# A change to a kernel

A Trainium2 kernel in raw Bass. Each change is traced through the code before it is run; then its result is given, and at the end why.

## The inputs

The reference program's inputs, by name, type and shape:

~~~text
L0_attn_a_hidden_states: float32 [2, 2048, 256]
L0_attn_a_Wq: float32 [256, 256]
L0_attn_a_Wk: float32 [256, 256]
L0_attn_a_Wv: float32 [256, 256]
L0_attn_a_Wc: float32 [256, 256]
L0_attn_a_terrace_mix: float32 [64]
L0_attn_a_index_decays: float32 [16, 64]
L0_attn_a_mega_decays: float32 [16]
L0_attn_b_w_gate: float32 [256, 4]
L0_attn_b_w_q: float32 [256, 128]
L0_attn_b_w_k: float32 [4, 256, 128]
L0_attn_b_w_v: float32 [4, 256, 256]
L0_attn_b_w_gk1: float32 [4, 256, 16]
L0_attn_b_w_gk2: float32 [4, 16, 128]
L0_attn_b_b_gk: float32 [4, 128]
L0_attn_b_w_ks: float32 [256, 128]
L0_attn_b_w_vs: float32 [256, 256]
L0_attn_b_w_gk1s: float32 [256, 16]
L0_attn_b_w_gk2s: float32 [16, 128]
L0_attn_b_b_gks: float32 [128]
L0_attn_b_w_g: float32 [256, 256]
L0_attn_b_w_o: float32 [256, 256]
L0_attn_b_norm_w: float32 [64]
L0_ffn_gate_w: float32 [16, 256]
L0_ffn_w_gate: float32 [16, 256, 128]
L0_ffn_w_up: float32 [16, 256, 128]
L0_ffn_w_down: float32 [16, 128, 256]
L0_ffn_ws_gate: float32 [256, 128]
L0_ffn_ws_up: float32 [256, 128]
L0_ffn_ws_down: float32 [128, 256]
~~~

## The kernel

This version passes the check below. Parts that the changes do not touch are left out, as marked.

~~~python
import numpy as np
import concourse.bass as bass
from concourse import mybir
from contextlib import ExitStack
F32 = mybir.dt.float32
BF16 = mybir.dt.bfloat16
U32 = mybir.dt.uint32
ALU = mybir.AluOpType
ACT = mybir.ActivationFunctionType
AX = mybir.AxisListType
ds = bass.ds
P = 128
B, L, D = 2, 2048, 256
T = B * L
KC = D // P
NT = L // P
LN_EPS = 1e-5
H, DH, SEG = 16, 16, 64
R = L // SEG
HH = H // 2
NOISE_EPS = 1e-5
MASKED = 1.0e30
CW = 512
EV = DH + 1
SCALE = float(DH) ** -0.5
Q_PARTS = ((0, 3), (0, 2), (0, 1))
K_REPS = (3, 2, 1)
SLOTS = 6
class Mem:
# ... lines 30 to 33 left out
    def sb(self, name, shape, dt=F32):
        return self.ctx.enter_context(self.nc.sbuf_tensor(self.tag + name, shape, dt))
    def ps(self, name, shape, dt=F32):
        return self.ctx.enter_context(self.nc.psum_tensor(self.tag + name, shape, dt))
# ... lines 38 to 48 left out
def make_identity(pool, ident, made):
    pool.memset(ident[:, :], 0.0).then_inc(made, 1)
# ... lines 51 to 53 left out
def phase_project(nc, x, wq, wk, wv, q_parts, k_parts, q_full, k_tok, v_tok, terrace_mix, index_decays, mega_decays,
                  tw, eid, decay, stream, sq, sk, kh, vh, vs,
                  ident, identb, mask):
    with ExitStack() as ctx:
        m = Mem(nc, ctx, "pj_")
        G = 4
        W = G * P
# ... lines 61 to 63 left out
        TW = SEG + P
# ... lines 65 to 74 left out
        part = m.sb("part", [P, 2, 4, 3, W], BF16)
# ... lines 76 to 97 left out
        def _(sp):
# ... lines 99 to 108 left out
            for u in range(2):
                sp.dma_start(tmix[u * SEG:(u + 1) * SEG, :], terrace_mix).then_inc(cin, 16)
                sp.dma_start(dec[u * SEG:(u + 1) * SEG, :], index_decays).then_inc(cin, 16)
            sp.dma_start(lam_raw[:, :], mega_decays.to_broadcast([R, H])).then_inc(cin, 16)
            for n in range(NS):
                b, st, u = n // NSB, n % NSB, n % 2
                if n == NSB + 1:
# ... lines 116 to 119 left out
                    for lo, hi in Q_PARTS:
                        for p in range(lo, hi):
                            sp.dma_start(sq[slot * DH:(slot + 1) * DH, 0, :], q_parts[p, 0:DH, :]).then_inc(head_in, 16)
                            slot += 1
                if n == NSB + 2:
                    slot = 0
                    for p, reps in enumerate(K_REPS):
                        for _ in range(reps):
                            sp.dma_start(sk[slot * DH:(slot + 1) * DH, 0, :], k_parts[p, 0:DH, :]).then_inc(head_in, 16)
# ... lines 129 to 131 left out
                    sp.dma_start(vs[0:SEG, 0, EV:NT * EV], v_tok[0, SEG:P, 0:(NT - 1) * EV]).then_inc(head_in, 16)
                    sp.dma_start(vs[SEG:P, 0, :], v_tok[0, 0:SEG, :]).then_inc(head_in, 16)
                for i, j in enumerate(ORDER):
# ... lines 135 to 142 left out
                    sp.dma_start(dst[:, b * D + half:b * D + half + P, st * W:(st + 1) * W].rearrange("s p t -> p s t"),
                                 part[:, u, j, :, :]).then_inc(stored[b][u], 16)
# ... lines 145 to 153 left out
            for j in range(1, P // R):
                sp.dma_start(decay[j * R:(j + 1) * R, :, :], decay[0:R, :, :]).then_inc(spread, 16)
            sp.wait_ge(spread, 16 * (P // R - 1))
# ... lines 157 to 162 left out
        def _(pool):
            pool.memset(eps[:, :], LN_EPS).then_inc(made, 1)
            pool.memset(ident[:, :], 0.0).then_inc(made, 1)
# ... lines 166 to 169 left out
            pool.iota(gap_i[:, :], pattern=[[1, R]], base=-1, channel_multiplier=-1).then_inc(cmade, 1)
# ... lines 171 to 175 left out
            pool.memset(mask32[SEG:P, 0:SEG], MASKED).then_inc(made, 1)
            pool.wait_ge(made, 6)
            pool.tensor_copy(identb[:, :], ident[:, :]).then_inc(made, 1)
# ... lines 179 to 183 left out
            pool.memset(mask[:, 1, 0:SEG], MASKED).then_inc(made, 1)
# ... lines 185 to 187 left out
            for n in range(NS):
                u = n % 2
                for j in range(2):
                    pool.wait_ge(s_c0, 4 * n + j + 3)
                    pool.tensor_tensor(rest[:, u, j, :], full[:, u, j, :], part[:, u, j, 0, :], ALU.subtract).then_inc(g_r, 1)
                for j in range(2):
                    pool.wait_ge(s_c1, 4 * n + j + 3)
                    pool.tensor_tensor(part[:, u, j, 2, :], rest[:, u, j, :], part[:, u, j, 1, :], ALU.subtract).then_inc(g_p2, 1)
            pool.wait_ge(g_p2, 2 * NS)
            pool.wait_ge(cdone, 3 + H)
            pool.affine_select(out=decay[0:R, :, :], in_=decay[0:R, :, :], compare_op=ALU.is_gt, fill=0.0, base=0,
                               pattern=[[0, H], [1, R]], channel_multiplier=-1).then_inc(cut, 1)
        @block.vector
        def _(dve):
# ... lines 202 to 221 left out
            for n in range(NS):
# ... lines 223 to 225 left out
                for i, j in ((0, 2), (1, 3)):
                    dve.wait_ge(s_full, 4 * n + i + 1)
                    nc.vector.tensor_copy(part[:, u, j, 0, :], full[:, u, j, :]).then_inc(s_c0, 1)
# ... lines 229 to 232 left out
                for i, j in ((0, 2), (1, 3)):
                    dve.wait_ge(s_r, 2 * n + i + 1)
                    nc.vector.tensor_copy(part[:, u, j, 1, :], rest[:, u, j, :]).then_inc(s_c1, 1)
                for i, j in ((2, 0), (3, 1)):
                    dve.wait_ge(s_full, 4 * n + i + 1)
                    nc.vector.tensor_copy(part[:, u, j, 0, :], full[:, u, j, :]).then_inc(s_c0, 1)
# ... lines 239 to 244 left out
                for i, j in ((2, 0), (3, 1)):
                    dve.wait_ge(g_r, 2 * n + j + 1)
                    nc.vector.tensor_copy(part[:, u, j, 1, :], rest[:, u, j, :]).then_inc(s_c1, 1)
# ... lines 248 to 255 left out
        def _(act):
            act.wait_ge(made, 1)
            def deviation(n):
                act.wait_ge(s_var, (n + 1) * G)
                nc.scalar.activation(std[:, n, :], mv[:, n, :, 1], ACT.Sqrt, bias=eps[:, 0:1]).then_inc(s_std, 1)
            def normalise(n):
# ... lines 262 to 264 left out
                for t in range(G):
                    ins = nc.scalar.activation(hn[:, t, :], x_s[:, n, t, :], ACT.Identity, bias=nbias[:, n, t:t + 1],
                                               scale=rstd[:, n, t:t + 1])
                ins.then_inc(s_hn, 1)
            def keep_turned(n):
                for k in range(KC):
# ... lines 271 to 273 left out
                    nc.scalar.copy(hT[:, n % 2, k, :], p_T[k][:, :]).then_inc(s_hT, 1)
            def keep_full(n, i):
# ... lines 276 to 280 left out
                nc.scalar.activation(full[:, n % 2, j, :], p_qk[(4 * n + i) % 3][:, :], ACT.Copy,
                                     scale=-SCALE if j < 2 else 1.0).then_inc(s_full, 1)
            def keep_v(n, i):
# ... lines 284 to 287 left out
                nc.scalar.copy(vv[:, b, :, :].rearrange("p h (t e) -> p t h e", e=EV)[:, t0:t0 + 2, :, 0:DH],
                               p_v[:, :, :].rearrange("p t (h e) -> p t h e", h=H)).then_inc(s_vv, 1)
            def keep_k(n, i):
                b, t0 = n // NSB, n % NSB * G + 2 * i
                act.wait_ge(s_kT, 2 * n + i + 1)
                nc.scalar.copy(kk[:, b, :, :].rearrange("p h (t e) -> p t h e", e=DH)[:, t0:t0 + 2, :, :],
                               p_k[i][:, :, :].rearrange("p t (h e) -> p t h e", h=H)).then_inc(s_kk, 1)
# ... lines 295 to 316 left out
            for u in range(2):
                nc.scalar.activation(eid[u * SEG:(u + 1) * SEG, :, u], dec[u * SEG:(u + 1) * SEG, :],
                                     ACT.Exp).then_inc(cdone, 1)
            act.wait_ge(s_lam, 2)
            for h in range(H):
                nc.scalar.activation(decay[0:R, h, :], gap[:, :], ACT.Exp, scale=lam[:, h:h + 1]).then_inc(cdone, 1)
        @block.tensor
        def _(pe):
            pe.wait_ge(made, 3)
            def turn(n):
# ... lines 327 to 329 left out
                for k in range(KC):
                    for t in range(G):
                        ins = nc.tensor.transpose(p_T[k][:, t * P:(t + 1) * P], hn[:, t, k * P:(k + 1) * P], ident[:, :])
# ... lines 333 to 341 left out
            def values(n, i):
                if n or i:
                    pe.wait_ge(s_vv, 2 * n + i)
                for t in range(2):
                    at = (2 * i + t) * P
                    for k in range(KC):
                        ins = nc.tensor.matmul(p_v[:, t, :], hT[:, n % 2, k, at:at + P], wv_s[:, k, :], start=(k == 0),
                                               stop=(k == KC - 1))
                ins.then_inc(s_v, 1)
            def turn_keys(n, i):
# ... lines 352 to 354 left out
                for t in range(2):
                    at = (2 * i + t) * P
                    for half in range(2):
                        ins = nc.tensor.transpose(p_k[i][:, t, half * P:(half + 1) * P],
                                                  full[:, n % 2, 2 + half, at:at + P], ident[:, :])
# ... lines 360 to 362 left out
            for n in range(NS):
# ... lines 364 to 366 left out
                values(n, 0)
                if n + 1 < NS:
                    turn(n + 1)
                values(n, 1)
                turn_keys(n, 0)
                turn_keys(n, 1)
CH = 1024
NQ = 4
KK = 3
QUADS = [(i, 7 - i, 8 + i, NT - 1 - i) for i in range(NQ)]
MISSING = 3.0e38
def phase_attend(nc, q_parts, k_parts, k_tok, v_tok, tw, eid, decay, sq, sk, kh, vh, vs, ident, identb, mask, Y, kv_dram, x, q_full, wc, kvc,
                 q0, x0, wc_s, own, state, keep):
# ... lines 380 to 386 stand in the diff
        NB = CH // P
        NS_B = 3
# ... lines 389 to 395 stand in the diff
            return g // NQ * UH + first[g % NQ] + k
        def unit_end(g):
            return unit(g, 0) + 1 + len(units[g % NQ])
        e_at = [P * t * (t - 1) // 2 for t in range(NT)]
        kvo = m.sb("kvo", [P, NT, KVW])
        E = m.sb("E", [P, P * NT * (NT - 1) // 2 + 4 * P])
        Tt = m.sb("Tt", [P, NQ, NQ, TW])
        TTs = m.sb("TTs", [P, 2, NQ * P])
        mn, rs = m.sb("mn", [P, NQ, NQ, KK]), m.sb("rs", [P, NQ, NQ, KK])
        top, diff = m.sb("top", [P, 2, NQ]), m.sb("diff", [P, 2, NQ, KK])
        f, fr = m.sb("f", [P, NQ, NQ, KK]), m.sb("fr", [P, NQ, KK])
        half = m.sb("half", [P, NQ, P // 2])
        tot, inv = m.sb("tot", [P, 2, NQ]), m.sb("inv", [P, 2, NQ])
        tot2, fi = m.sb("tot2", [P, NQ]), m.sb("fi", [P, NQ, KK])
# ... lines 410 to 416 stand in the diff
        M = m.ps("M", [P, CW])
        s_ready = m.sem("ready")
        qk_in = [m.sem(f"qk_in{u}") for u in range(2)]
        kv_in = [m.sem(f"kv_in{u}") for u in range(2)]
        QK_LOADS, KV_LOADS = 16 * 2 * SLOTS, 16 * 4
        s_S, s_mn, s_E = m.sem("S_written"), m.sem("minima"), m.sem("E_done")
        s_top, s_diff, s_f = m.sem("top"), m.sem("diff"), m.sem("f")
        s_half = m.sem("half_sums")
        s_ds, s_w, s_c2 = m.sem("diag_sums"), m.sem("weights"), m.sem("c2")
        s_tot, s_inv = m.sem("tot"), m.sem("inv")
        s_TT, s_TTs, s_O, s_invt, s_Y = m.sem("TT"), m.sem("TTs"), m.sem("OT"), m.sem("inv_t"), m.sem("Y")
        s_P, s_pc, s_pT, s_pTs = m.sem("pcs_mm"), m.sem("pcs_copy"), m.sem("pcsT_mm"), m.sem("pcsT_copy")
        s_kvo, s_KV, s_kvr, s_K2 = m.sem("kvo"), m.sem("KV"), m.sem("kvr"), m.sem("K2")
        s_own, kvc_in, s_keep = m.sem("own"), m.sem("kvc_in"), m.sem("keep")
        s_den, s_kvn, ahead = m.sem("den"), m.sem("kvn"), m.sem("ahead")
# ... lines 432 to 434 left out
        def _(sp):
            def load_qk(n):
                u, slot = n % 2, 0
                for lo, hi in Q_PARTS:
                    for part in range(lo, hi):
                        sp.dma_start(sq[slot * DH:(slot + 1) * DH, u, :],
                                     q_parts[part, n * DH:(n + 1) * DH, :]).then_inc(qk_in[u], 16)
                        slot += 1
                slot = 0
                for part, reps in enumerate(K_REPS):
                    for _ in range(reps):
                        sp.dma_start(sk[slot * DH:(slot + 1) * DH, u, :],
                                     k_parts[part, n * DH:(n + 1) * DH, :]).then_inc(qk_in[u], 16)
                        slot += 1
            def load_kv(n):
# ... lines 450 to 452 left out
                sp.dma_start(vs[0:SEG, u, EV:NT * EV], v_tok[n, SEG:P, 0:(NT - 1) * EV]).then_inc(kv_in[u], 16)
                sp.dma_start(vs[SEG:P, u, :], v_tok[n, 0:SEG, :]).then_inc(kv_in[u], 16)
            load_qk(1)
            load_kv(1)
            for n in range(NHEAD):
                if n + 2 < NHEAD:
# ... lines 459 to 461 left out
                    sp.wait_ge(s_kvo, n + 1)
                    load_kv(n + 2)
                sp.wait_ge(s_kvn, n + 1)
                sp.dma_start(kv_dram[n, :, :, :].rearrange("d r e -> r d e"),
                             kvn[:, n % 2, :].rearrange("r (d e) -> r d e", d=DH)).then_inc(kv_out[n % 2], 16)
                if n == H + 1:
                    for u in range(2):
                        sp.wait_ge(kv_out[u], 16 * (n // 2 + 1))
                    sp.dma_start(kvc[:, :, :, :], kv_dram[0:H, :, :, :].rearrange("(j h) d r e -> (h d) j r e", j=KC)
                                 ).then_inc(kvc_in, 16)
                    sp.dma_start(q0[:, :, :], q_full[:, 0:4 * P].rearrange("(k p) t -> p k t", k=KC)).then_inc(ahead, 16)
                    sp.dma_start(x0[:, :, :], rows(x, 0, 4)).then_inc(ahead, 16)
                    sp.dma_start(wc_s[:, :, :], wc).then_inc(ahead, 16)
            sp.wait_ge(ahead, 48)
            for u in range(2):
                sp.wait_ge(kv_out[u], 16 * (NHEAD // 2))
# ... lines 478 to 485 stand in the diff
            def differences(g):
                pool.wait_ge(s_top, g + 1)
                pool.tensor_tensor(diff[:, g % 2, :, :], mn[:, g % NQ, :, :],
                                   top[:, g % 2, :].unsqueeze(2).to_broadcast([P, NQ, KK]), ALU.subtract
                                   ).then_inc(s_diff, 1)
            def weights(g):
                q = g % NQ
                pool.wait_ge(s_f, g + 1)
                pool.wait_ge(s_ds, g + 1)
                pool.tensor_tensor(fr[:, :, :], f[:, q, :, :], rs[:, q, :, :], ALU.mult).then_inc(s_w, 1)
# ... lines 496 to 500 left out
                pool.tensor_tensor(fi[:, :, :], f[:, q, :, :], inv[:, g % 2, :].unsqueeze(2).to_broadcast([P, NQ, KK]),
# ... lines 502 to 505 left out
                h = g // NQ % H
                pool.tensor_tensor(c2[:, g % 2, :, :, PAD:PAD + 2],
                                   fi[:, :, :].unsqueeze(3).to_broadcast([P, NQ, KK, 2]),
                                   eid[:, h, :].unsqueeze(1).unsqueeze(1).to_broadcast([P, NQ, KK, 2]),
                                   ALU.mult).then_inc(s_c2, 1)
            def diag_sums(g):
                pool.wait_ge(s_E, unit(g, 0) + 1)
                w = P // 2
                pool.tensor_tensor(half[:, :, 0:w], Tt[:, g % NQ, :, SEG:SEG + w], Tt[:, g % NQ, :, SEG + w:TW], ALU.add
# ... lines 515 to 521 left out
                pool.wait_ge(s_half, step)
                pool.tensor_tensor(rs[:, g % NQ, :, 0], half[:, :, 0], half[:, :, 1], ALU.add).then_inc(s_ds, 1)
            def products(n, t0, t1):
                u = n % 2
                if t0 == 0:
                    if n:
                        pool.wait_ge(kv_in[u], (n // 2 + u) * KV_LOADS)
                    if n:
                        pool.wait_ge(s_KV, n)
# ... lines 531 to 537 stand in the diff
                    ins.then_inc(s_kvo, 1)
            differences(0)
            diag_sums(0)
            for g in range(NG):
                n, q = divmod(g, NQ)
                weights(g)
                if q == 3:
                    products(n, 0, 5)
                elif n and q == 0:
                    products(n - 1, 5, 10)
                elif n and q == 1:
                    products(n - 1, 10, NT)
                if g + 1 < NG:
                    differences(g + 1)
                    diag_sums(g + 1)
            products(NHEAD - 1, 5, NT)
# ... lines 554 to 571 left out
        def _(act):
            act.wait_ge(s_ready, 1)
            def window_exps(g):
                q = g % NQ
                v = unit(g, 0)
                if g >= NQ:
                    act.wait_ge(s_P, g - NQ + 1)
                act.wait_ge(s_mn, v + 1)
                for s in range(NQ):
                    at = s // 2 * CW + s % 2 * TW
                    ins = nc.scalar.activation(Tt[:, q, s, :], S[v % NS_B][:, at:at + TW], ACT.Exp,
                                               bias=mn[:, q, s, 0:1], scale=-1.0)
                ins.then_inc(s_E, 1)
# ... lines 585 to 595 stand in the diff
            def keep_pcs(n):
# ... lines 597 to 603 stand in the diff
                    act.wait_ge(s_KV, n)
                nc.scalar.copy(pcsT[:, :], M[:, :]).then_inc(s_pTs, 1)
            def keep_kvr(n):
# ... lines 607 to 613 stand in the diff
            for g in range(NG):
# ... lines 615 to 620 stand in the diff
                        if k == 1:
                            factors(g)
                        if n and k == 4 and q == 0:
# ... lines 624 to 631 stand in the diff
            keep_kvr(NHEAD - 1)
        @block.vector
        def _(dve):
            nc.vector.tensor_scalar(keep[:, :], tw[:, :], 1.0 / SCALE, -1.0 / SCALE, ALU.mult, ALU.add).then_inc(s_keep, 1)
            dve.wait_ge(s_ready, 1)
            def window_minima(g):
                v = unit(g, 0)
                dve.wait_ge(s_S, v + 1)
                nc.vector.tensor_reduce(
                    mn[:, g % NQ, :, 0].rearrange("p (b s) -> p b s", b=2),
                    S[v % NS_B][:, :].rearrange("p (b c) -> p b c", b=2)[:, :, 0:2 * TW].rearrange(
                        "p b (s c) -> p b s c", s=2), AX.X, ALU.min).then_inc(s_mn, 1)
# ... lines 644 to 652 stand in the diff
                nc.vector.tensor_reduce(top[:, g % 2, :], mn[:, q, :, :], AX.X, ALU.min).then_inc(s_top, 1)
            def inverses(g):
# ... lines 655 to 661 stand in the diff
            def outputs(g):
                n, q = divmod(g, NQ)
                b, h = divmod(n, H)
                o = M[:, 0:NQ * EV].rearrange("p (s e) -> p s e", s=NQ)
                dve.wait_ge(s_O, g + 1)
                nc.vector.reciprocal(inv_t[:, g % 2, :], o[:, :, DH]).then_inc(s_invt, 1)
                dve.wait_ge(s_invt, g + 1)
                for c in range(2):
                    ins = nc.vector.scalar_tensor_tensor(
                        Y[:, b * NT + c * 8 + q:b * NT + c * 8 + 8 - q:7 - 2 * q, h * DH:(h + 1) * DH], o[:, 2 * c:2 * c + 2, 0:DH], tw[:, 0:1],
                        inv_t[:, g % 2, 2 * c:2 * c + 2].unsqueeze(2).to_broadcast([P, 2, DH]), ALU.mult, ALU.mult)
                ins.then_inc(s_Y, 1)
# ... lines 674 to 680 stand in the diff
                if n >= 2:
                    dve.wait_ge(kv_out[u], n // 2 * 16)
                nc.vector.tensor_scalar(kvn[:, u, :], M[0:R, 0:DH * DH], rden[:, 0:1], None, ALU.mult).then_inc(s_kvn, 1)
            window_minima(0)
            for k in range(1, 1 + len(units[0])):
                minima(0, k)
            tops(0)
            for g in range(NG):
                n, q = divmod(g, NQ)
                if g + 1 == NG:
# ... lines 691 to 697 left out
                for k in range(1, 1 + len(units[(g + 1) % NQ])):
# ... lines 699 to 708 left out
            normalise(NHEAD - 1)
        @block.tensor
        def _(pe):
            def window(g):
                n, q = divmod(g, NQ)
                u, v = n % 2, unit(g, 0)
                if q == 0 and n:
                    pe.wait_ge(qk_in[u], (n // 2 + u) * QK_LOADS)
                if v >= NS_B:
                    pe.wait_ge(s_E, v - NS_B + 1)
                for b in range(2):
                    for x in STRIPS:
                        nc.tensor.matmul(S[v % NS_B][x, b * CW:b * CW + 2 * TW], identb[:, x],
                                         mask[:, 1 if q == 0 and b == 0 else 0, :], start=True, stop=True)
                    for s in range(2 * b, 2 * b + 2):
                        t = QUADS[q][s]
                        lo = 0 if t else SEG
                        at = b * CW + s % 2 * TW
                        for x in STRIPS:
                            ins = nc.tensor.matmul(S[v % NS_B][x, at + lo:at + TW],
                                                   sq[:, u, t * P + x.start:t * P + x.stop],
                                                   sk[:, u, t * P - SEG + lo:(t + 1) * P], start=False, stop=True,
                                                   skip_group_check=True)
                ins.then_inc(s_S, 1)
# ... lines 733 to 766 stand in the diff
                u = n % 2
                if q == 0 and n:
                    pe.wait_ge(kv_in[u], (n // 2 + u) * KV_LOADS)
                if g == 0:
                    pe.wait_ge(s_ready, 3)
                pe.wait_ge(s_TTs, g + 1)
                for s, t in enumerate(QUADS[q]):
                    for x in STRIPS:
                        v = vs if x.stop <= SEG else vh
                        ins = nc.tensor.matmul(M[x, s * EV:(s + 1) * EV], TTs[:, g % 2, s * P + x.start:s * P + x.stop],
                                               v[:, u, t * EV:(t + 1) * EV], start=True, stop=True)
                ins.then_inc(s_O, 1)
            touched = set()
            def add_to(j, cols, lhsT, rhs, n):
                ins = nc.tensor.matmul(pcs[j * R:(j + 1) * R, cols[0]:cols[1]].rearrange("p (b c) -> p b c", c=P),
# ... lines 782 to 784 left out
            def sums(g, s, parts):
                n, q = divmod(g, NQ)
                t = QUADS[q][s]
                if s == 0:
                    pe.wait_ge(s_c2, g + 1)
                    if q == 0 and n:
                        pe.wait_ge(s_pc, n)
                ins = None
                if 0 in parts:
                    ins = add_to(t % 4, (t // 4 * P, t // 4 * P + P), c2[:, g % 2, s, 0, PAD - 2 * t:PAD - 2 * t + R],
                                 Tt[:, q, s, SEG:TW].unsqueeze(1), n)
                for j, (c0, w) in enumerate(chunks(t)):
                    if j not in parts:
                        continue
                    for x in range(min(4, w // P)):
                        nb = (w // P - x + 3) // 4
                        at = e_at[t] + c0 + x * P
                        ins = add_to(x, (2 * j * P, (2 * j + nb) * P),
                                     c2[:, g % 2, s, 1 + j, PAD - 2 * t:PAD - 2 * t + R],
                                     E[:, at:at + nb * 4 * P].rearrange("p (b c) -> p b c", c=4 * P)[:, :, 0:P], n)
                if s == NQ - 1 and 1 in parts:
                    ins.then_inc(s_P, 1)
            def turn_pcs(n):
                pe.wait_ge(s_pc, n + 1)
                pe.wait_ge(s_Y, min(n * NQ + NQ + 2, NG))
# ... lines 810 to 831 stand in the diff
            def next_sums(g, s, parts):
                if g >= 1:
                    sums(g - 1, s, parts)
            def next_scores(g, k):
                if g + 1 < NG and k <= len(units[(g + 1) % NQ]):
                    scores(g + 1, k)
            for g in range(NG):
# ... lines 839 to 869 stand in the diff
        m = Mem(nc, ctx, "mg_")
        G = 2
        W = G * P
        NS = T // W
        SS = W // SEG
        LW = 2 * W
        ident = m.sb("ident", [P, P])
        kvc1 = m.sb("kvc1", [P, KC, R, DH])
        qs, x_s = m.sb("qT", [P, KC, T - LW]), m.sb("x", [P, (T - LW) // P, D])
# ... lines 879 to 885 left out
        varied, half, rstd, shift, nbias = (m.sb(k, [P, NR]) for k in ("varied", "half", "rstd", "shift", "nbias"))
# ... lines 887 to 891 left out
        def queries(n, k, t, s):
            at = n * W + t * P + s * SEG
            return q0[:, k, at:at + SEG] if at < LW else qs[:, k, at - LW:at - LW + SEG]
# ... lines 895 to 897 left out
        def _(sp):
            for c in range(1, NS // 2):
                at = slice((c - 1) * LW, c * LW)
# ... lines 901 to 903 left out
                if c == 1:
                    sp.dma_start(kvc1[:, :, :, :], kv_dram[H:2 * H, :, :, :].rearrange("(j h) d r e -> (h d) j r e", j=KC)
                                 ).then_inc(kv_in, 16)
        @block.gpsimd
        def _(pool):
            pool.memset(ident[:, :], 0.0).then_inc(made, 1)
            pool.wait_ge(made, 1)
            pool.affine_select(out=ident[:, :], in_=ident[:, :], compare_op=ALU.not_equal, fill=1.0, base=0,
# ... lines 912 to 938 left out
        def _(act):
            for n in range(NS):
# ... lines 941 to 943 left out
                nc.scalar.copy(yT[:, n % 2, :, :], p_T[n % 2][:, :, :]).then_inc(s_yT, 1)
                if n >= 7 and n % 2 and (n - 7) // 2 < K:
                    k = (n - 7) // 2
                    act.wait_ge(s_rstd, 4 * (k + 1))
                    for a in range(k * 4, (k + 1) * 4):
                        nc.scalar.activation(hx[:, a, 0:D], Y[:, a, :], ACT.Identity, bias=nbias[:, a:a + 1],
                                             scale=rstd[:, a:a + 1]).then_inc(s_hn, 1)
# ... lines 951 to 1037 left out
def phase_moe(nc, acc, tw, gate, w_gu, w_down, xs, yb, memory_rows, x_out, tag, hx, K):
    with ExitStack() as ctx:
# ... lines 1040 to 1042 left out
        W = G * P
# ... lines 1044 to 1051 left out
        ident = m.sb("ident", [P, P])
# ... lines 1053 to 1065 left out
        varied, half = m.sb("varied", [P, NTT]), m.sb("half", [P, NTT])
# ... lines 1067 to 1080 left out
        before, step_at = m.sb("before", [P, NE]), m.sb("step_at", [P, NE])
# ... lines 1082 to 1095 left out
        bank = [m.ps(f"b{j}", [P, W]) for j in range(8)]
# ... lines 1097 to 1213 left out
        def _(act):
            def front(n):
                act.wait_ge(s_rstd, 4 * (1 + sum(n >= z for _, z in SETS)))
                for t in range(G):
                    nc.scalar.activation(hx[:, n * G + t, 0:D], acc[:, n * G + t, :], ACT.Identity,
                                         bias=nbias[:, n * G + t:n * G + t + 1],
                                         scale=rstd[:, n * G + t:n * G + t + 1]).then_inc(s_hn, 1)
# ... lines 1221 to 1225 left out
            for n in range(NS):
                u = n % 2
                for k in range(KC):
# ... lines 1229 to 1231 left out
                    nc.scalar.copy(hT[:, u, k, :], p_T[k][:, :]).then_inc(s_hT, 1)
# ... lines 1233 to 1237 left out
                nc.scalar.activation(ex[:, :, :], p_l[:, 0:G * NE].rearrange("p (g e) -> p g e", g=G), ACT.Exp,
                                     scale=-1.0).then_inc(s_ex, 1)
# ... lines 1240 to 1246 left out
            for t in range(NTILE + 1):
                if t < NTILE:
# ... lines 1249 to 1251 left out
                    nc.scalar.copy(xT[:, t % 2, :, :].rearrange("p k t -> p (k t)"), p_T[t % 2][:, 0:D]).then_inc(s_xTs, 1)
# ... lines 1253 to 1261 left out
        def _(dve):
# ... lines 1263 to 1284 left out
            for n in range(NS):
# ... lines 1286 to 1330 left out
                nc.vector.tensor_reduce(slot_f[:, :, :], mine[:, :, :, :], AX.X, ALU.add).then_inc(s_chain, 1)
# ... lines 1332 to 1353 left out
            nc.vector.tensor_reduce(pe_j[:, :], before[:, :], AX.X, ALU.add).then_inc(s_spread, 1)
            nc.vector.tensor_tensor(step_at[:, :], step_at[:, :], before[:, :], ALU.mult).then_inc(s_spread, 1)
            dve.wait_ge(s_spread, 3)
            nc.vector.tensor_reduce(row_j[:, :], step_at[:, :], AX.X, ALU.add).then_inc(s_spread, 1)
            nc.vector.tensor_scalar(spread[:, 0, :], ident[:, :], pe_j[:, 0:1], None, ALU.mult).then_inc(s_spread, 1)
# ... lines 1359 to 1362 left out
            nc.vector.tensor_scalar(spread[:, 1, :], ident[:, :], row_j[:, 0:1], None, ALU.mult).then_inc(s_spread, 1)
# ... lines 1364 to 1404 left out
        def _(pe):
# ... lines 1406 to 1500 left out
            def turn_h(t):
# ... lines 1502 to 1504 left out
                nc.tensor.transpose(bank[2 + t % 2][:, 0:P], hd[:, t % 2, :], ident[:, :]).then_inc(s_hT2, 1)
# ... lines 1506 to 1528 left out
GH, GK, GV = 4, 32, 64
# ... lines 1530 to 1532 left out
def phase_route(nc, acc, tw_f, yb, w_gate, gx, hT_dram, tw_dram, weights, w_gk1t, w_gk2, w12):
    with ExitStack() as ctx:
# ... lines 1535 to 1537 left out
        W = G * P
# ... lines 1539 to 1541 left out
        ident = m.sb("ident", [P, P])
# ... lines 1543 to 1546 left out
        half = m.sb("half", [P, NTT])
# ... lines 1548 to 1659 left out
        def _(act):
            act.wait_ge(made, 14)
            def front(n):
                t0 = first_tile(n)
                act.wait_ge(s_rstd, 4 * (1 + sum(n >= z for _, z in SETS)))
                for t in range(G):
                    at = n * G + t
                    nc.scalar.activation(hx[:, t0 + t, 0:D], acc[:, t0 + t, :], ACT.Identity,
                                         bias=nbias[:, at:at + 1], scale=rstd[:, at:at + 1]).then_inc(s_hn, 1)
            def keep(n):
                u = n % 2
                for k in range(KC):
# ... lines 1672 to 1675 left out
                    nc.scalar.copy(hT[:, u, k, :], p_T[k][:, :]).then_inc(s_hT, 1)
            front(0)
            keep(0)
            for n in range(NS):
                act.wait_ge(s_dist, n + 1)
                nc.scalar.activation(ex[:, :, :], dist[:, :, :], ACT.Exp).then_inc(s_ex, 1)
# ... lines 1682 to 1685 left out
            for e in range(MS):
                act.wait_ge(w12_mm, e + 1)
                nc.scalar.copy(w12[:, e, :, :].rearrange("p k n -> p (k n)"), p_T[e % 2][:, 0:KC * P]).then_inc(w12_in, 1)
        @block.vector
        def _(dve):
# ... lines 1691 to 1714 left out
            for n in range(NS):
# ... lines 1716 to 1719 left out
                nc.vector.tensor_reduce(mx[:, :], logit, AX.X, ALU.max).then_inc(s_chain, 1)
# ... lines 1721 to 1726 left out
                nc.vector.tensor_reduce(esum[:, :], ex[:, :, :], AX.X, ALU.add).then_inc(s_chain, 1)
# ... lines 1728 to 1774 left out
                nc.vector.tensor_reduce(slot_f[:, :, :], mine[:, :, :, :], AX.X, ALU.add).then_inc(s_tw, 1)
# ... lines 1776 to 1836 left out
def phase_gla(nc, gx, hT_dram, wq, wk, wv, w12, bg, yb, o_dram, ident, later, won, wo, nw):
    with ExitStack() as ctx:
        m = Mem(nc, ctx, "gl_")
        U = 4
        UP = U * P
        BK = 64
        BH = BK // 2
        NCHUNK = CAP // P
        NG = NCHUNK * (B + 1)
        NSTATE = B * NM + B
        BLOCKS = (4, 8, 16, 32, 64)
        BASE, TOP = 0, len(BLOCKS) + 1
# ... lines 1849 to 1864 left out
        X, Y = m.sb("X", [P, 2, TOP + 1, UP]), m.sb("Y", [P, 2, TOP + 1, UP])
# ... lines 1866 to 1870 left out
        small = m.sb("small", [P, 2, GH, 2, BK])
# ... lines 1872 to 1875 left out
        S = m.ps("S", [P, GH, 512])
        O = m.ps("O", [P, 512])
        GB = [m.ps(f"GB{j}", [P, 512]) for j in range(3)]
        def part(lo, width):
# ... lines 1880 to 1885 left out
        turned = [m.sem(f"turned{u}") for u in range(2)]
# ... lines 1887 to 1890 left out
        s_sc, s_mask, s_diag, s_far, s_cross, s_out, s_y, s_pu, s_S, s_bd = (
            m.sem(k) for k in ("sc", "mask", "diag", "far", "cross", "out", "y", "pu", "S", "bd"))
# ... lines 1893 to 1911 left out
        def _(sp):
# ... lines 1913 to 1920 left out
            def load_turned(a):
                if a >= 2:
                    sp.wait_ge(s_v, 2 * (a - 2) + 2)
                for k in range(KC):
                    for c in range(2):
                        sp.dma_start(hT[:, a % 2, k, 2 * c:2 * c + 2, :], hT_v[a // (B + 1), k, c]).then_inc(turned[a % 2], 16)
# ... lines 1927 to 2036 left out
        def _(act):
# ... lines 2038 to 2046 left out
            def gates(a):
# ... lines 2048 to 2050 left out
                if shared(a):
                    nc.scalar.activation(zb[:, :], GB[2][:, :], ACT.Identity, bias=bg[:, NM:NM + 1]).then_inc(s_zb, 1)
                else:
                    for u in range(U):
                        ins = nc.scalar.activation(zb[:, u * P:(u + 1) * P], GB[2][:, u * P:(u + 1) * P], ACT.Identity,
                                                   bias=bg[:, u:u + 1])
# ... lines 2057 to 2060 left out
                nc.scalar.activation(az[:, :], az[:, :], ACT.Exp, scale=-1.0).then_inc(s_gate, 1)
                act.wait_ge(s_gate, 3 * a + 2)
                nc.scalar.activation(ln[:, :], az[:, :], ACT.Ln, bias=1.0).then_inc(s_gate, 1)
            def exp_whole(a):
# ... lines 2065 to 2069 left out
                nc.scalar.activation(eP[:, :], c[:, :], ACT.Exp, scale=1.0 / GATE_NORM).then_inc(s_ex, 1)
            def exps(a):
                act.wait_ge(s_r, a + 1)
                nc.scalar.activation(eR[:, :], r[:, :], ACT.Exp, scale=1.0 / GATE_NORM).then_inc(s_ex, 1)
                act.wait_ge(s_d, 3 * a + 3)
                nc.scalar.activation(eD[:, :], d[:, :], ACT.Exp, scale=1.0 / GATE_NORM).then_inc(s_ex, 1)
                nc.scalar.activation(eN[:, :], d[:, :], ACT.Exp, scale=-1.0 / GATE_NORM).then_inc(s_ex, 1)
            def carry(a, levels):
                z = a % 2
                for i in levels:
# ... lines 2080 to 2089 left out
                    nc.scalar.copy(x1[:, :, 0:s], x0[:, :, 0:s]).then_inc(s_Xc, 1)
# ... lines 2091 to 2096 left out
            def keep_far(i, p):
# ... lines 2098 to 2100 left out
                nc.scalar.copy(A[0:BK, p, :, :, BK:P], far_at[0:BK, :, :, :]).then_inc(s_far, 1)
# ... lines 2102 to 2108 left out
            def keep_kE(i):
# ... lines 2110 to 2112 left out
                nc.scalar.copy(kE[:, :, :].rearrange("p u k -> p (u k)"), O[:, :]).then_inc(s_kE, 1)
            def keep_y(i, p):
# ... lines 2115 to 2121 left out
                nc.scalar.copy(ysb[:, q % NY, :, :].rearrange("p v n -> p (v n)"), O[:, :]).then_inc(s_y, 1)
# ... lines 2123 to 2285 left out
        def _(pe):
# ... lines 2287 to 2305 left out
            def gate(a):
                if shared(a):
                    pe.wait_ge(turned[a % 2], (a // (B + 1) // 2 + 1) * 64)
# ... lines 2309 to 2465 left out
def phase_final(nc, acc, hT_dram, o_dram, yb, ident, wg, won, tw, hT, hx):
    with ExitStack() as ctx:
        m = Mem(nc, ctx, "fn_")
        G = 4
        W = G * P
        NS = T // W
        NB = 3
        half = m.sb("half", [P, G * GH])
# ... lines 2474 to 2478 left out
        sq, silu = m.sb("sq", [P, 2, G * D]), m.sb("silu", [P, 2, G * D])
# ... lines 2480 to 2487 left out
        s_g, s_silu, s_mix, s_sq, s_gated, s_inv, s_y = (
            m.sem(k) for k in ("g", "silu", "mix", "sq", "gated", "inv", "y"))
# ... lines 2490 to 2535 left out
        def _(act):
# ... lines 2537 to 2552 left out
            for n in range(NS):
                for k in range(KC):
# ... lines 2555 to 2557 left out
                    nc.scalar.copy(yT[:, k, :], p_T[:, k, :]).then_inc(s_yT, 1)
# ... lines 2559 to 2562 left out
            for a in range(G):
                nc.scalar.activation(hx[:, a, 0:D], acc[:, a, :], ACT.Identity, bias=nbias[:, a:a + 1],
                                     scale=rstd[:, a:a + 1]).then_inc(s_hn, 1)
# ... lines 2566 to 2661 left out
def build(nc, a, ctx):
# ... lines 2663 to 2669 left out
    Y = whole(nc.sbuf_tensor("stream", [P, B * NT, D], F32))
    tw = whole(nc.sbuf_tensor("stream_tw", [P, NTT, TOPK], F32))
    with ExitStack() as shared:
        gate_w = shared.enter_context(nc.sbuf_tensor("am_gate", [P, 1], F32))
        eid = shared.enter_context(nc.sbuf_tensor("am_eid", [P, H, 2], F32))
        decay = shared.enter_context(nc.sbuf_tensor("am_decay", [P, H, R], F32))
        sq = shared.enter_context(nc.sbuf_tensor("am_sq", [SLOTS * DH, 2, L], BF16))
        sk = shared.enter_context(nc.sbuf_tensor("am_sk", [SLOTS * DH, 2, L], BF16))
# ... lines 2678 to 2680 left out
        ident = shared.enter_context(nc.sbuf_tensor("am_ident", [P, P], F32))
# ... lines 2682 to 2700 left out
    with ExitStack() as shared:
        def tile(name, shape):
            return shared.enter_context(nc.sbuf_tensor("ready_" + name, shape, F32))
        ident, wg, won = tile("ident", [P, P]), tile("wg", [P, KC, D]), tile("won", [P, KC, D])
        wo, nw = tile("wo", [P, KC, D]), tile("nw", [P, 1])
        tw_b, hT = tile("tw_b", [P, NTT, TOPK]), tile("hT", [P, 2, KC, 4 * P])
        with ExitStack() as kept:
            def early(name, shape):
                return kept.enter_context(nc.sbuf_tensor("ready_" + name, shape, F32))
# ... lines 2710 to 2722 left out
def kernel(**inputs):
    import concourse.bacc as bacc
    from concourse.bass_utils import run_bass_kernel_spmd
    def chunks(w):
        return np.ascontiguousarray(w.reshape(KC, P, -1).transpose(1, 0, 2))
    def stacked(w, shared):
        return np.concatenate([w, shared[None]]).reshape(len(w) + 1, KC, P, -1).transpose(2, 0, 1, 3)
    def part(prefix):
# ... lines 2731 to 2767 left out
~~~

## The check

Each version is built for the chip and then run in the instruction-level simulator with its race detector on. The run must end, and the outputs must be finite and agree with the reference within bounds. A version can fail by a data race, a semaphore race, a deadlock, NaN or inf, wrong values, a read of memory that it has not written, or a refusal by the build. The simulator fills memory that was never written with NaN and refuses most reads of bytes that still belong to an earlier tile. The race detector takes semaphore waits and drains, with what follows from them, as order. Queue order serves between TensorE's matmuls and transposes, except in the row-tile case below; on another engine it does not order a compute instruction's write after an earlier compute instruction's read, whatever the distance. It also counts as data races, when nothing orders them, two engines on one PSUM bank and 32-partition quadrant, reads included; two matmuls from different row tiles of one tiling mode into one bank and quadrant; and two Pool instructions in which different Q7 cores both read or both write the same 16 partitions, the cores being counted from each operand's start partition. A wait on an engine's compute instruction covers its earlier compute instructions. Most reads of SBUF or PSUM bytes last written under another tensor's name are refused, padding included.

## Change 1, to the kernel above

~~~diff
--- before.py
+++ after.py
@@ -380,7 +380,7 @@
     with ExitStack() as ctx:
         m = Mem(nc, ctx, "at_")
         TW = SEG + P
-        KVW = DH * DH + 1
+        KVW = DH * DH
         NHEAD = B * H
         NG = NHEAD * NQ
         PAD = R - 2
@@ -389,7 +389,13 @@
         STRIPS = [slice(x, x + R) for x in range(0, P, R)]
         def chunks(t):
             return [(c, min(CH, t * P - c)) for c in range(0, t * P, CH)]
-        units = [[(s, j, c0, w) for s, t in enumerate(QUADS[q]) for j, (c0, w) in enumerate(chunks(t))] for q in range(NQ)]
+        def blocks(q):
+            every = [(s, j, c0, w) for s, t in enumerate(QUADS[q]) for j, (c0, w) in enumerate(chunks(t))]
+            small = [[b for b in every if b[3] == w] for w in sorted({b[3] for b in every if b[3] <= CW})]
+            paired = [pair for pair in small if len(pair) == 2]
+            alone = [[b] for b in every if not any(b in pair for pair in paired)]
+            return alone + paired
+        units = [blocks(q) for q in range(NQ)]
         first = [sum(1 + len(u) for u in units[:q]) for q in range(NQ + 1)]
         UH = first[NQ]
         def unit(g, k):
@@ -410,7 +416,7 @@
         c2 = m.sb("c2", [P, 2, NQ, KK, 2 * PAD + 2])
         inv_t = m.sb("inv_t", [P, 2, NQ])
         pcs_s, pcsT = m.sb("pcs_s", [P, CW]), m.sb("pcsT", [P, CW])
-        kvr, kvn = m.sb("kvr", [P, KVW]), m.sb("kvn", [R, 2, DH * DH])
+        kvr, kvn = m.sb("kvr", [P, KVW + 1]), m.sb("kvn", [R, 2, DH * DH])
         den, rden = m.sb("den", [R, 1]), m.sb("rden", [R, 1])
         S = [m.ps(f"S{j}", [P, CH]) for j in range(NS_B)]
         pcs = m.ps("pcs", [P, CW])
@@ -478,8 +484,7 @@
         @block.gpsimd
         def _(pool):
             pool.memset(mn[:, :, :, :], MISSING)
-            pool.memset(rs[:, :, :, :], 0.0)
-            pool.memset(kvo[:, :, DH * DH:KVW], 1.0).then_inc(s_ready, 1)
+            pool.memset(rs[:, :, :, :], 0.0).then_inc(s_ready, 1)
             pool.memset(c2[:, :, :, :, :], 0.0).then_inc(s_ready, 1)
             pool.memset(vs[0:SEG, :, 0:EV], 0.0).then_inc(s_ready, 1)
             pool.wait_ge(s_ready, 3)
@@ -531,7 +536,7 @@
                 k3 = kh[:, u, :].rearrange("p (t d) -> p t d", t=NT)
                 v3 = vh[:, u, :].rearrange("p (t e) -> p t e", t=NT)
                 for t in range(t0, t1):
-                    ins = pool.tensor_tensor(kvo[:, t, 0:DH * DH].rearrange("p (d e) -> p d e", d=DH),
+                    ins = pool.tensor_tensor(kvo[:, t, :].rearrange("p (d e) -> p d e", d=DH),
                                              k3[:, t, :].unsqueeze(2).to_broadcast([P, DH, DH]),
                                              v3[:, t, 0:DH].unsqueeze(1).to_broadcast([P, DH, DH]), ALU.mult)
                 if t1 == NT:
@@ -585,11 +590,13 @@
             def exps(g, k):
                 q = g % NQ
                 v = unit(g, k)
-                s, j, c0, w = units[q][k - 1]
-                at = e_at[QUADS[q][s]] + c0
                 act.wait_ge(s_mn, v + 1)
-                nc.scalar.activation(E[:, at:at + w], S[v % NS_B][:, 0:w], ACT.Exp, bias=mn[:, q, s, 1 + j:2 + j],
-                                     scale=-1.0, accum_out=rs[:, q, s, 1 + j:2 + j]).then_inc(s_E, 1)
+                for i, (s, j, c0, w) in enumerate(units[q][k - 1]):
+                    at = e_at[QUADS[q][s]] + c0
+                    ins = nc.scalar.activation(E[:, at:at + w], S[v % NS_B][:, i * CW:i * CW + w], ACT.Exp,
+                                               bias=mn[:, q, s, 1 + j:2 + j], scale=-1.0,
+                                               accum_out=rs[:, q, s, 1 + j:2 + j])
+                ins.then_inc(s_E, 1)
             def factors(g):
                 act.wait_ge(s_diff, g + 1)
                 nc.scalar.activation(f[:, g % NQ, :, :], diff[:, g % 2, :, :], ACT.Exp, scale=-1.0).then_inc(s_f, 1)
@@ -597,7 +604,8 @@
                 act.wait_ge(s_P, (n + 1) * NQ)
                 if n:
                     act.wait_ge(s_pT, n)
-                nc.scalar.copy(pcs_s[:, :], pcs[:, :]).then_inc(s_pc, 1)
+                    act.wait_ge(s_K2, n)
+                nc.scalar.activation(pcs_s[:, :], pcs[:, :], ACT.Copy, accum_out=kvr[:, KVW:KVW + 1]).then_inc(s_pc, 1)
             def keep_pcsT(n):
                 act.wait_ge(s_pT, n + 1)
                 if n:
@@ -607,7 +615,7 @@
                 act.wait_ge(s_KV, n + 1)
                 if n:
                     act.wait_ge(s_K2, n)
-                nc.scalar.copy(kvr[:, :], M[:, 0:KVW]).then_inc(s_kvr, 1)
+                nc.scalar.copy(kvr[:, 0:KVW], M[:, 0:KVW]).then_inc(s_kvr, 1)
             window_exps(0)
             for k in range(1, 1 + len(units[0])):
                 exps(0, k)
@@ -615,6 +623,8 @@
                 n, q = divmod(g, NQ)
                 if g + 1 < NG:
                     window_exps(g + 1)
+                    if n and q == 3:
+                        keep_kvr(n - 1)
                     last = len(units[(g + 1) % NQ])
                     for k in range(1, 1 + last):
                         exps(g + 1, k)
@@ -624,8 +634,6 @@
                             keep_pcs(n - 1)
                         if n and k == 5 and q == 1:
                             keep_pcsT(n - 1)
-                        if n and k == 5 and q == 2:
-                            keep_kvr(n - 1)
             factors(NG - 1)
             keep_pcs(NHEAD - 1)
             keep_pcsT(NHEAD - 1)
@@ -644,9 +652,16 @@
             def minima(g, k):
                 q = g % NQ
                 v = unit(g, k)
-                s, j, c0, w = units[q][k - 1]
+                at = [s * KK + 1 + j for s, j, c0, w in units[q][k - 1]]
+                w = units[q][k - 1][0][3]
                 dve.wait_ge(s_S, v + 1)
-                nc.vector.tensor_reduce(mn[:, q, s, 1 + j:2 + j], S[v % NS_B][:, 0:w], AX.X, ALU.min).then_inc(s_mn, 1)
+                if len(at) == 1:
+                    nc.vector.tensor_reduce(mn[:, q, :, :].rearrange("p s k -> p (s k)")[:, at[0]:at[0] + 1],
+                                            S[v % NS_B][:, 0:w], AX.X, ALU.min).then_inc(s_mn, 1)
+                else:
+                    nc.vector.tensor_reduce(mn[:, q, :, :].rearrange("p s k -> p (s k)")[:, at[0]:at[1] + 1:at[1] - at[0]],
+                                            S[v % NS_B][:, :].rearrange("p (i c) -> p i c", i=2)[:, :, 0:w], AX.X, ALU.min
+                                            ).then_inc(s_mn, 1)
             def tops(g):
                 q = g % NQ
                 dve.wait_ge(s_mn, unit_end(g))
@@ -655,7 +670,7 @@
                 dve.wait_ge(s_tot, g + 1)
                 nc.vector.reciprocal(inv[:, g % 2, :], tot[:, g % 2, :]).then_inc(s_inv, 1)
             def keep_transposed(g):
-                dve.wait_ge(s_TT, 2 * g + 2)
+                dve.wait_ge(s_TT, g + 1)
                 if g >= 2:
                     dve.wait_ge(s_O, g - 1)
                 nc.vector.tensor_copy(TTs[:, g % 2, :], M[:, :]).then_inc(s_TTs, 1)
@@ -674,7 +689,7 @@
             def normalise(n):
                 u = n % 2
                 dve.wait_ge(s_K2, n + 1)
-                nc.vector.tensor_scalar(den[:, :], M[0:R, DH * DH:KVW], NOISE_EPS, None, ALU.add).then_inc(s_den, 1)
+                nc.vector.tensor_scalar(den[:, :], M[0:R, KVW:KVW + 1], NOISE_EPS, None, ALU.add).then_inc(s_den, 1)
                 dve.wait_ge(s_den, 2 * n + 1)
                 nc.vector.reciprocal(rden[:, :], den[:, :]).then_inc(s_den, 1)
                 dve.wait_ge(s_den, 2 * n + 2)
@@ -733,34 +748,33 @@
             def scores(g, k):
                 n, q = divmod(g, NQ)
                 u, v = n % 2, unit(g, k)
-                s, j, c0, w = units[q][k - 1]
-                t = QUADS[q][s]
                 if v >= NS_B:
                     pe.wait_ge(s_E, v - NS_B + 1)
-                for c in range(0, w, CW):
-                    cw = min(CW, w - c)
-                    for x in STRIPS:
-                        ins = nc.tensor.matmul(S[v % NS_B][x, c:c + cw], sq[:, u, t * P + x.start:t * P + x.stop],
-                                               sk[:, u, c0 + c:c0 + c + cw], start=True, stop=True)
+                for i, (s, j, c0, w) in enumerate(units[q][k - 1]):
+                    t = QUADS[q][s]
+                    for c in range(0, w, CW):
+                        cw = min(CW, w - c)
+                        at = i * CW + c
+                        for x in STRIPS:
+                            ins = nc.tensor.matmul(S[v % NS_B][x, at:at + cw], sq[:, u, t * P + x.start:t * P + x.stop],
+                                                   sk[:, u, c0 + c:c0 + c + cw], start=True, stop=True)
                 ins.then_inc(s_S, 1)
-            def transposes(g, e):
+            def turned(g):
                 q = g % NQ
-                if e == 0:
-                    pe.wait_ge(s_E, unit(g, 0) + 1)
-                    if g:
-                        pe.wait_ge(s_Y, g)
-                    if g >= NQ and q == 2:
-                        pe.wait_ge(s_pTs, g // NQ)
-                    if g >= NQ and q == 3:
-                        pe.wait_ge(s_kvr, g // NQ)
-                    if g >= 2 * NQ and q == 0:
-                        pe.wait_ge(s_kvn, g // NQ - 1)
-                else:
-                    pe.wait_ge(s_TT, 2 * g + 1)
-                half = slice(e * SEG, (e + 1) * SEG)
+                pe.wait_ge(s_E, unit(g, 0) + 1)
+                if g:
+                    pe.wait_ge(s_Y, g)
+                if g >= NQ and q == 2:
+                    pe.wait_ge(s_pTs, g // NQ)
+                if g >= 2 * NQ and q == 0:
+                    pe.wait_ge(s_kvr, g // NQ - 1)
+                    pe.wait_ge(s_kvn, g // NQ - 1)
                 for s in range(NQ):
-                    ins = nc.tensor.transpose(M[:, s * P + e * SEG:s * P + (e + 1) * SEG],
-                                              Tt[half, q, s, e * SEG:e * SEG + P], ident[half, half])
+                    for e in range(2):
+                        for x in STRIPS:
+                            ins = nc.tensor.matmul(M[x, s * P + e * SEG:s * P + (e + 1) * SEG],
+                                                   Tt[:, q, s, e * SEG + x.start:e * SEG + x.stop],
+                                                   ident[:, e * SEG:(e + 1) * SEG], start=True, stop=True)
                 ins.then_inc(s_TT, 1)
             def values(g):
                 n, q = divmod(g, NQ)
@@ -810,22 +824,26 @@
                 if n == NHEAD - 1:
                     pe.wait_ge(s_kvn, n)
                 for j in range(4):
-                    ins = nc.tensor.transpose(M[:, j * P:(j + 1) * P], pcs_s[:, j * P:(j + 1) * P], ident[:, :])
+                    for x in STRIPS:
+                        ins = nc.tensor.matmul(M[x, j * P:(j + 1) * P], pcs_s[:, j * P + x.start:j * P + x.stop], ident[:, :],
+                                               start=True, stop=True)
                 ins.then_inc(s_pT, 1)
-            def products(n):
-                pe.wait_ge(s_pTs, n + 1)
-                pe.wait_ge(s_kvo, n + 1)
-                pe.wait_ge(s_Y, min(n * NQ + NQ + 3, NG))
-                for t in range(NT):
+            def products(n, part):
+                if part == 0:
+                    pe.wait_ge(s_pTs, n + 1)
+                    pe.wait_ge(s_kvo, n + 1)
+                    pe.wait_ge(s_Y, min(n * NQ + NQ + 3, NG))
+                for t in range(part * NT // 2, (part + 1) * NT // 2):
                     j = t % 4
                     ins = nc.tensor.matmul(M[j * R:(j + 1) * R, 0:KVW],
                                            pcsT[:, t // 4 * P + j * R:t // 4 * P + (j + 1) * R], kvo[:, t, :],
                                            start=(t < 4), stop=(t >= NT - 4))
-                ins.then_inc(s_KV, 1)
+                if part == 1:
+                    ins.then_inc(s_KV, 1)
             def decayed(n):
                 pe.wait_ge(s_kvr, n + 1)
                 pe.wait_ge(s_Y, min(n * NQ + NQ + 4, NG))
-                nc.tensor.matmul(M[0:R, 0:KVW], decay[:, n % H, :], kvr[:, :], start=True, stop=True).then_inc(s_K2, 1)
+                nc.tensor.matmul(M[0:R, 0:KVW + 1], decay[:, n % H, :], kvr[:, :], start=True, stop=True).then_inc(s_K2, 1)
             window(0)
             for k in range(1, 1 + len(units[0])):
                 scores(0, k)
@@ -839,31 +857,31 @@
                 n, q = divmod(g, NQ)
                 if g + 1 < NG:
                     window(g + 1)
+                if n and q == 3:
+                    products(n - 1, 1)
                 next_sums(g, 0, (0, 1))
                 next_scores(g, 1)
-                transposes(g, 0)
+                turned(g)
+                next_scores(g, 2)
                 next_sums(g, 1, (0, 1))
-                next_scores(g, 2)
-                transposes(g, 1)
                 next_sums(g, 2, (0,))
                 next_scores(g, 3)
+                values(g)
                 next_sums(g, 2, (1,))
-                values(g)
                 next_scores(g, 4)
-                next_sums(g, 3, (0,))
+                next_sums(g, 3, (0, 1))
                 next_scores(g, 5)
-                next_sums(g, 3, (1,))
                 if n and q == 1:
                     turn_pcs(n - 1)
                 if n and q == 2:
-                    products(n - 1)
+                    products(n - 1, 0)
                 if n and q == 3:
                     decayed(n - 1)
-                next_scores(g, 6)
             for s, parts in ((0, (0, 1)), (1, (0, 1)), (2, (0, 1)), (3, (0, 1))):
                 sums(NG - 1, s, parts)
             turn_pcs(NHEAD - 1)
-            products(NHEAD - 1)
+            products(NHEAD - 1, 0)
+            products(NHEAD - 1, 1)
             decayed(NHEAD - 1)
 def phase_merge(nc, x, q_full, Y, kvc, q0, x0, wc_s, kv_dram, own, state, keep, hx, K):
     with ExitStack() as ctx:
~~~

### Trace

1. The diff, hunk by hunk.
 - `KVW` goes from 257 to 256, and `kvo` shrinks with it.
 - `units` becomes lists of blocks, equal widths up to 512 being paired.
 - `kvr` is `[P, 257]`.
 - Pool setup: the ones memset of `kvo` goes, and `s_ready` moves to the `rs` memset. Pool products write all of `kvo[:, t, :]`.
 - ACT: `exps` loops over a pair. `keep_pcs` gains `accum_out=kvr[:, KVW:KVW + 1]` and a wait on `s_K2`. `keep_kvr` copies 256 columns and moves to `q == 3`, after `window_exps(g + 1)`.
 - DVE: paired `minima`, `s_TT` counted once per group, `normalise` reading column 256.
 - PE: paired `scores`. `transposes` becomes `turned`, with changed waits on `s_kvr`. `turn_pcs` uses matmuls, `products` is split in two, `decayed` spans 257 columns, and the main loop is reordered.

2. Units. QUADS are (0,7,8,15), (1,6,9,14), (2,5,10,13), (3,4,11,12).
 - q=0 has widths 896, 1024, 1024, 896: 4 units.
 - q=1 has 128, 768, 1024, 128, 1024, 768: 4 alone plus one pair, 5 units.
 - q=2 has one pair of 256: 5 units.
 - q=3 has pairs of 384 and of 512 plus two of 1024: 4 units.
 The largest count is 5, so dropping `next_scores(g, 6)` loses nothing. `k == 4 and q == 0` works on `units[1]` (5 units), and `k == 5 and q == 1` on `units[2]` (5 units). Both still fire.

3. Paired operands. The second block of a pair starts at column 512, which is the second bank of an `S` tensor, and a 512-wide block fits it. In `minima` at q=1, `at` is [1, 8], and the slice `1:9:7` gives two elements. For q=3 and width 512, `at` is [4, 11], and `4:12:7` stays within 12. The input is `[P, 2, w]` and the reduction over X gives `[P, 2]`. All blocks of a unit finish before the single `s_S` and `s_E` increments. This closes.

4. `s_ready`: the `rs`, `c2` and `vs` memsets give three, matching `pool.wait_ge(s_ready, 3)`. The unmarked `mn` memset precedes them. `kvo` has no ones column left and no reader of one: `products` uses `kvo[:, t, :]` of 256 columns, all written by Pool.

5. Does the new denominator mean the same? The old column 256 summed transposed `pcs` over all tokens, and now the sum of each `pcs` row goes into `kvr[:, 256]`. Row j*R+r holds the tiles with t % 4 == j, so the sum is the same. `keep_pcs(n)` waits `s_K2` >= n before overwriting the column that `decayed(n - 1)` read. `decayed` waits `s_kvr`, a later ACT instruction that covers `keep_pcs`. An accumulator output overwrites its destination here, since `rs` is reused every four groups with no clearing. This closes, apart from whether `s_K2` is reached (step 9).

6. `turned`: the stationary operand `Tt[:, q, s, e*64+x]` is 128 by 32 and the moving operand is `ident[:, e*64:e*64+64]`. So `M[r, s*P+e*64+c]` equals `Tt[e*64+c, q, s, e*64+r]`, which is the old transpose. The highest column is 64+128 = 192 = TW. One `s_TT` increment per group fits `dve.wait_ge(s_TT, g + 1)`. `turn_pcs` is the same construction on full blocks.

7. Split accumulation in the single bank `M`. `products(n - 1, 0)` runs at the end of q=2, with t from 0 to 7. Then comes `window(g + 1)`, which writes only `S`, then `products(n - 1, 1)` with t from 8 to 15. No other matmul touches `M` between them. The `start` flags fall at t < 4, one per quadrant, and the Trainium skill's PSUM page has the cleared bits belong to bank and quadrant. The wait `s_Y` >= (n-1)*4+7 = g+1 at g=4n+2 covers `outputs(g)`. The sum is intact.

8. Who protects `M` until `keep_kvr` has read it? Take g=7 (n=1, q=3).
 - PE issues `window(8)`, `products(0, 1)` (so `s_KV` becomes 1), `sums(6, 0, ...)`, `scores(8, 1)`, then `turned(7)`, which writes all of `M`.
 - ACT issues `window_exps(8)`, then `keep_kvr(0)`: `act.wait_ge(s_KV, n + 1)` and `nc.scalar.copy(kvr[:, 0:KVW], M[:, 0:KVW])`.
 The old code had `if g >= NQ and q == 3: pe.wait_ge(s_kvr, g // NQ)`, and that line is removed. The new `s_kvr` wait applies only at `g >= 2 * NQ and q == 0`, so not at g=7. Can another wait stand in for it?
 - `turned(7)` waits `s_E` >= unit(7,0)+1, an exponent from ACT's previous iteration, and `s_Y` >= 7, which is `outputs(6)`.
 - `scores(8, 1)` has v = unit(8,1) and waits `s_E` >= v-2, which covers units up to v-3. `window_exps(8)` is unit v-1, and `keep_kvr(0)` follows even that, so it is not covered.
 - `sums(6, 0, ...)` waits `s_c2` >= 7. That needs Pool's `weights(6)` and `factors(6)`, issued by ACT at g=6 before `keep_kvr(0)`.
 Some DVE and Pool lines on the way to `c2(6)` are left out, but the printed semaphores on that path carry nothing from `keep_kvr(0)`. `decayed(0)`, which does wait `s_kvr`, is issued after `turned(7)`.
 So the ACT read of `M[:, 0:256]` and the PE write of the same bank, all four quadrants, have no order. The Trainium skill says that two engines on one bank and quadrant collide, reads included. The race repeats at every q=3 that calls `keep_kvr`.

9. Last trip. NHEAD = 32 and NG = 128. At g=127, n=31 and q=3, but `keep_kvr(n - 1)` stands under `if g + 1 < NG`, which is false. `keep_kvr(30)` is never issued. After the loop ACT runs `keep_pcs(31)`, which waits `s_K2` >= 31. That count comes from `decayed(30)`, which waits `s_kvr` >= 31, while only `keep_kvr(0..29)` have run, giving 30. The remaining `keep_kvr(31)` stands behind `keep_pcs(31)` on ACT. PE and ACT would wait for ever, a second certain fault.

10. Remaining places. `kvn` waits at q=0 still guard `M` after `decayed`. `E` and `Tt` are reused after `s_P`, which still fires in `sums(g, 3, (0, 1))`. `values` follows `turned` through `s_TTs`. These close.

11. Weighing. The unordered read and write of `M` occurs first at g=7 and does not depend on timing, since no semaphore chain joins them. The cycle of step 9 stands at g=127, near the end of the phase. Nothing suggests a refusal by the build. The forecast is a data race on the `M` bank. A hang is the alternative if the run stops before races are reported.

Verdict before the run: it fails with a data race (chance of passing: 2 in 100).

### Result

The version failed with a data race.

~~~text
PsumBankConflict: PSUM bank conflict (core 0): Activation READ(at_M) and the earlier PE WRITE(at_M) both use PSUM bank 7, partitions 0-31, and nothing orders them: the earlier instruction is PE instruction #1282 and engine Activation is only synchronized with PE instructions through #1262.
Prior Instruction I-13026 :  PE Matmult out=[dt.float32@at_M_set+128:[[512, 32], [1, 64]]] in=[dt.float32@am_ident_set:[[128, 128], [1, 64]], dt.float32@at_Tt_set+2496:[[3072, 128], [1, 32]]] start_tensor_calc=True stop_tensor_calc=True tile_size=(128, 32) tile_position=(0, 0) 
Current Instruction I-6283 : ACT TensorCopy wait:S[at_KV]>=1 out=[dt.float32@at_kvr_set:[[257, 128], [1, 256]]] in=[dt.float32@at_M_set:[[512, 128], [1, 256]]]  update:S[at_kvr]++1
~~~

## Trying a fix

Step 8 found this fault. The read of `at_M` waiting `S[at_KV]>=1` is `keep_kvr(0)`; the 64-column matmul from `at_Tt_set+2496` is `turned(7)`, PE #1282, beyond #1262. The repair needs its `s_kvr` wait and, for step 9, `keep_kvr(30)` at g=127.

~~~diff
--- before.py
+++ after.py
@@ -622,8 +622,8 @@
             for g in range(NG):
                 n, q = divmod(g, NQ)
+                if n and q == 3:
+                    keep_kvr(n - 1)
                 if g + 1 < NG:
                     window_exps(g + 1)
-                    if n and q == 3:
-                        keep_kvr(n - 1)
                     last = len(units[(g + 1) % NQ])
                     for k in range(1, 1 + last):
@@ -767,4 +767,6 @@
                 if g >= NQ and q == 2:
                     pe.wait_ge(s_pTs, g // NQ)
+                if g >= NQ and q == 3:
+                    pe.wait_ge(s_kvr, g // NQ)
                 if g >= 2 * NQ and q == 0:
                     pe.wait_ge(s_kvr, g // NQ - 1)
~~~

At g=4n+3 `turned(g)` now waits `s_kvr` >= n. `keep_kvr(n - 1)` needs only `products(n - 1, 1)` and the older `decayed(n - 2)`, both ahead of `turned(g)` on PE, and no new exponent. At g=127 it runs too, so `decayed(30)` and then `keep_pcs(31)` can go on. The remaining risk is a new cycle or hidden race through the left-out DVE and Pool lines, which seems small. Chance of passing: 87 in 100.

The patched version passed the check.

The run confirms the two hunks together, in the simulator only: no run tested either alone, so the hang at g=127 was never shown. The patch cures the race with needed order. It gives up an overlap: `window_exps(g + 1)` now stands behind the copy's wait for `products(n - 1, 1)`. The `s_kvr` wait at q=0 could go, since `decayed` has already waited for that count.

## Why change 1 failed

The deciding rule is in the message and the Trainium skill's PSUM page: two engines on one bank and quadrant must be ordered, reads included. Before the change the q=3 wait held PE's next write of `M` until the copy was done. A chip can be harmed: where the two accesses overlap, that page gives `PSUM_COLLISION` and wrong reads, and where PE runs ahead the products themselves are overwritten.

The trace in hindsight. Step 8 decided it, and its deleted wait, first trip and pair hold. Step 9's recount holds too: `keep_kvr(0..29)` give 30 while `decayed(30)` needs 31 and `keep_pcs(31)` needs its `s_K2`. That hang was not run, since the race stopped the run; the patched version lacks it because `keep_kvr(n - 1)` now stands outside `if g + 1 < NG`. Step 5 took from the reuse of `rs` that the accumulator output overwrites, which partly rested on left-out lines. The patched version keeps that `accum_out` and passed, so in the simulator the doubt is settled. Step 8's path through `c2` also crossed left-out lines; the message confirms that nothing there orders the pair.

To carry over. When a PSUM evacuation is moved within the loop, check that the next writer of that bank on another engine is still ordered after it, by a wait on its semaphore or through a chain of waits that covers it, and that the moved call still runs on the last trip under its new condition.
